# A change to a kernel

A Trainium2 kernel in raw Bass. Each change is traced through the code before it is run; then its result is given, and at the end why.

## The inputs

From the reference program:

~~~python
kernel_name = 'mk_conv_seq_d1_conv_nchw128_1b53e5'
~~~

The reference program's inputs, by name, type and shape:

~~~text
x: float32 [16, 128, 64, 64]
L0_conv_fc1_w: float32 [256, 128]
L0_conv_fc1_b: float32 [256]
L0_conv_dw_w: float32 [256, 1, 3, 3]
L0_conv_dw_b: float32 [256]
L0_conv_in_proj_w: float32 [512, 256]
L0_conv_in_proj_b: float32 [512]
L0_conv_x_proj_w: float32 [2, 48, 256]
L0_conv_dt_proj_w: float32 [2, 256, 16]
L0_conv_dt_proj_b: float32 [2, 256]
L0_conv_A_log: float32 [2, 256, 16]
L0_conv_Ds: float32 [2, 256]
L0_conv_out_norm_w: float32 [256]
L0_conv_out_norm_b: float32 [256]
L0_conv_out_proj_w: float32 [256, 256]
L0_conv_out_proj_b: float32 [256]
L0_conv_norm_w: float32 [256]
L0_conv_norm_b: float32 [256]
L0_conv_fc2_w: float32 [128, 256]
L0_conv_fc2_b: float32 [128]
~~~

## The kernel

This version passes the check below. Parts that the changes do not touch are left out, as marked.

~~~python
from contextlib import ExitStack
import numpy as np
import concourse.bass as bass
from concourse import mybir
ALU = mybir.AluOpType
ACT = mybir.ActivationFunctionType
F32 = mybir.dt.float32
BF16 = mybir.dt.bfloat16
IMAGES, DIM, H, W = 16, 128, 64, 64
P = 128
INNER, STATES, RANK, DIRS = 256, 16, 16, 2
HALVES = INNER // P
TOKENS = H * W
WIN = 512
WINS = TOKENS // WIN
BLOCKS = WIN // P
HALF = WIN // 2
PRES = TOKENS // HALF
ROWS = HALF // W
STEPS = DIRS * WINS
TAPS = 9
PARTS = 3
SPREAD = PARTS * STATES
C_AT, DT_AT = 64, 96
LOW = DT_AT + RANK
EPS = 1e-6
RING = 4
LAG = 3
CONV_SLOTS = range(7, 12)
CONV_CUTS = (0, 5, 10, 14, 17, 20)
C_PAIRS = 4
C_RING = 2 * C_PAIRS
LN_EXP_SET = "natural_log_exp_and_others"
SILU_SET = "silu_and_others"
class Step:
    def __init__(self, b, k, w, parity, first_image, last_image):
# ... lines 37 to 41 left out
        self.last = last_image and k == 1 and w0 == WINS - 1
        self.pre = not last_image
        self.pre_index = (b + 1) * PRES + k * WINS + w
# ... lines 45 to 57 left out
        if k == 1:
            self.post1 = w0 is None or w0 >= 1
            self.post2 = w0 is None or w0 >= 2
            self.p1 = b * WINS + w - 1
            self.p2 = b * WINS + w - 2
            self.p1_window, self.p2_window = w * -1 + WINS, w * -1 + (WINS + 1)
        else:
            self.post1 = w0 == 0 and not first_image
            self.post2 = w0 in (0, 1) and not first_image
            self.p1 = b * WINS - 1
            self.p1_window = 0
            self.p2 = b * WINS - 2 + w
            self.p2_window = 1 - w if w0 in (0, 1) else 0
def walk(engine, do_step):
    def image(b, first, last):
        for k in range(DIRS):
            head = WINS if first and k == 1 else 2
            for w in range(head):
                do_step(Step(b, k, w, w % 2, first, last))
            if head < WINS:
                with engine.Fori(1, WINS // 2 - 1) as j:
                    for par in range(2):
                        do_step(Step(b, k, 2 * j + par, par, first, last))
                for w in range(WINS - 2, WINS):
                    do_step(Step(b, k, w, w % 2, first, last))
    image(0, True, False)
    with engine.Fori(1, IMAGES - 1) as b:
        image(b, False, False)
    image(IMAGES - 1, False, True)
def blocks_of(window):
    if isinstance(window, int):
        return slice(window * BLOCKS, (window + 1) * BLOCKS)
    return bass.ds(window * BLOCKS, BLOCKS)
def wait(engine, sem, value):
    if isinstance(value, int) and value <= 0:
        return
    engine.wait_ge(sem, value)
def build(nc, d):
    ctx = ExitStack()
    with ctx:
        def sb(name, shape, dt=F32):
            return ctx.enter_context(nc.sbuf_tensor(name, shape, dt))
        def ps(name, shape):
            return ctx.enter_context(nc.psum_tensor(name, shape, F32))
        def sem(name):
            return ctx.enter_context(nc.semaphore(name))
        x_flat = d["x"].rearrange("b c h w -> b c (h w)")
        out_flat = d["out"].rearrange("b c h w -> b c (h w)")
        c_dram = nc.dram_tensor("c_scratch", (2, STATES, WIN), F32, kind="Internal").ap()
        xi_dram = nc.dram_tensor("xi_scratch", (IMAGES, P, HALVES, TOKENS), F32, kind="Internal").ap()
        z_dram = nc.dram_tensor("z_scratch", (IMAGES, P, HALVES, TOKENS), F32, kind="Internal").ap()
        ident = sb("ident", [P, P])
        select = sb("select", [SPREAD, STATES, P], BF16)
        minus = sb("minus", [SPREAD, 2, LOW], BF16)
        conv_w = sb("conv_w", [P, TAPS, INNER])
        edge_w = sb("edge_w", [TAPS + 1, INNER])
        in_w = sb("in_w", [P, HALVES, 2 * INNER])
        in_b = sb("in_b", [P, 2, HALVES])
# ... lines 116 to 119 left out
        A = sb("A", [P, DIRS, HALVES, STATES])
        D = sb("D", [P, DIRS, HALVES])
        D_sum = sb("D_sum", [P, HALVES])
        norm1_w = sb("norm1_w", [P, HALVES])
        norm1_b = sb("norm1_b", [P, HALVES])
        norm2_w = sb("norm2_w", [P, HALVES])
        norm2_b = sb("norm2_b", [P, HALVES])
        out_w = sb("out_w", [P, HALVES, INNER])
        out_b = sb("out_b", [1, INNER])
        fc2_w = sb("fc2_w", [P, HALVES, DIM])
        fc2_b = sb("fc2_b", [P, 1])
        minus_half = sb("minus_half", [P, BLOCKS])
        x_halo = sb("x_halo", [P, ROWS + 2, W + 2])
        edge_rows = sb("edge_rows", [TAPS + 1, HALF])
        hidden = sb("hidden", [P, HALVES, HALF])
        xi_out = sb("xi_out", [P, HALVES, HALF])
        z_out = sb("z_out", [P, HALVES, HALF])
        xi = [sb(f"xi{i}", [P, HALVES, WIN]) for i in range(2)]
        dt = [sb(f"dt{i}", [P, HALVES, WIN]) for i in range(2)]
        dtx = [sb(f"dtx{i}", [P, HALVES, WIN]) for i in range(2)]
        parts = [sb(f"parts{i}", [SPREAD, WIN], BF16) for i in range(2)]
        part_high = sb("part_high", [SPREAD, WIN], BF16)
        part_mid = sb("part_mid", [SPREAD, WIN], BF16)
# ... lines 143 to 152 left out
        yt = sb("yt", [P, BLOCKS, INNER])
        gated = sb("gated", [P, HALVES, WIN])
        z_in = sb("z_in", [P, HALVES, WIN])
        o = sb("o", [P, BLOCKS, INNER])
        o_t = sb("o_t", [P, HALVES, WIN])
# ... lines 158 to 165 left out
        minus_f32 = y0[0:SPREAD, STATES:STATES + 2, 0:LOW]
        dw_all = h[:, :, :, :].rearrange("p a b c -> p (a b c)")[:, 0:TAPS * INNER].rearrange("p (a b) -> p a b", a=TAPS)
        fc1_t = decay[:, 0, 0, 0:INNER]
        edge_scale = decay[0:TAPS + 1, 1, 0, 0:INNER]
        fc2_b_in = c_rows[:, 0, 0:1]
        b_bank = [ps(f"b_bank{i}", [P, WIN]) for i in range(2)]
        u_bank = [ps(f"u_bank{a}", [P, WIN]) for a in range(HALVES)]
        y_bank = ps("y_bank", [P, BLOCKS, INNER])
        post_bank = ps("post_bank", [P, WIN])
        pre_bank = ps("pre_bank", [P, WIN])
        z_banks = [post_bank, pre_bank]
        s_const = sem("constants_loaded")
        s_setup_dve = sem("setup_vector")
        s_setup_act = sem("setup_scalar")
        s_setup_pe = sem("setup_tensor")
        s_halo = sem("halo_loaded")
        s_xi_in = sem("xi_window_loaded")
        s_z_in = sem("z_window_loaded")
        s_x_in = sem("x_window_loaded")
        s_xi_st = sem("xi_stored")
        s_z_st = sem("z_stored")
        s_out_st = sem("output_stored")
        s_b = sem("b_broadcast")
        s_cst = sem("c_stored")
        s_c = [sem(f"c_pair{i}_loaded") for i in range(C_PAIRS)]
# ... lines 191 to 215 left out
        s_conv = sem("conv_ready")
# ... lines 217 to 228 left out
        s_g = sem("norm1_affine_done")
        s_gz = sem("gated_ready")
# ... lines 231 to 236 left out
        constants = [
            (ident[:, :], d["ident"]),
            (select_f32, d["select"].rearrange("r (j p) -> r j p", p=P)),
            (minus_f32, d["minus"].rearrange("r (i m) -> r i m", m=LOW)),
            (dw_all, d["dw_rep"].rearrange("p (t n) -> p t n", t=TAPS)),
            (fc1_t, d["fc1_t"]),
            (edge_w[:, :], d["edge_w"]),
            (edge_scale, d["edge_scale"]),
            (in_w[:, :, :], d["in_w_t"].rearrange("(a p) n -> p a n", p=P)),
# ... lines 246 to 248 left out
            (norm1_w[:, :], d["norm1_w"]),
            (norm1_b[:, :], d["norm1_b"]),
            (norm2_w[:, :], d["norm2_w"]),
            (norm2_b[:, :], d["norm2_b"]),
            (out_w[:, :, :], d["out_w_t"].rearrange("(a p) n -> p a n", p=P)),
            (out_b[:, :], d["out_b"]),
            (fc2_w[:, :, :], d["fc2_w_t"].rearrange("(a p) n -> p a n", p=P)),
            (fc2_b_in, d["fc2_b"]),
        ]
        SETUP_DVE = 9
        block = ctx.enter_context(nc.Block())
        @block.sync
        def _(sp):
            for where, what in constants:
                sp.dma_start(where, what).then_inc(s_const, 16)
            def ahead(*values):
                for v in values:
                    if isinstance(v, bass.AP):
                        sp.lower_ap_dma(v)
                    elif not isinstance(v, int):
                        sp.lower_val(v)
            def load_pre(q, b, hw):
                top, bottom = hw == 0, hw == PRES - 1
                inner = x_halo[:, :, 1:W + 1]
                if top:
                    pieces = [(0, 1, None), (1, ROWS + 2, 0)]
                elif bottom:
                    pieces = [(ROWS + 1, ROWS + 2, None), (0, ROWS + 1, hw * ROWS - 1)]
                else:
                    pieces = [(0, 2, hw * ROWS - 1), (2, ROWS + 2, hw * ROWS + 1)]
                src = [d["zero_row"].rearrange("p (r w) -> p r w", r=1) if row is None
                       else d["x"][b, :, row:row + hi - lo, :] for lo, hi, row in pieces]
                ahead(q, *src)
                wait(sp, s_conv, q)
                if isinstance(q, int) and q == 0:
                    sp.wait_ge(s_setup_dve, SETUP_DVE)
                for (lo, hi, _), rows in zip(pieces, src):
                    sp.dma_start(inner[:, lo:hi, :], rows).then_inc(s_halo, 16)
                sp.dma_start(edge_rows[:, :], d["edge_rows"][hw]).then_inc(s_halo, 16)
            def store_pre(q, b, hw):
                tok = slice(hw * HALF, (hw + 1) * HALF)
                xi_to, z_to = xi_dram[b, :, :, tok], z_dram[b, :, :, tok]
                ahead(q + 1, xi_to, z_to)
                wait(sp, s_xia, q + 1)
                sp.dma_start(xi_to, xi_out[:, :, :]).then_inc(s_xi_st, 16)
                wait(sp, s_za, q + 1)
                sp.dma_start(z_to, z_out[:, :, :]).then_inc(s_z_st, 16)
            def load_window(s1, b, k, win, par, skips=0):
                src = xi_dram[b, :, :, win * WIN:(win + 1) * WIN]
                stored = 16 * (b * PRES + 2 * win + 2)
                ahead(skips, stored, s1 - 1, 2 * s1, 2 * (s1 - 1), src)
                wait(sp, s_skip, skips)
                wait(sp, s_xi_st, stored)
                wait(sp, s_dtx, 2 * (s1 - 1))
                wait(sp, s_low, s1 - 1)
                wait(sp, s_lin, 2 * s1)
                sp.dma_start(xi[par][:, :, :], src).then_inc(s_xi_in, 16)
                sp.dma_start(low_w[:, :, :], d["low_w"][k].rearrange("(a p) n -> p a n", p=P)).then_inc(s_xi_in, 16)
                sp.dma_start(dt_w[DT_AT:LOW, :], d["dt_w_t"][k]).then_inc(s_xi_in, 16)
                sp.dma_start(dt_b[:, :], d["dt_b"][k]).then_inc(s_xi_in, 16)
            def load_z(p, b, win):
                src = z_dram[b, :, :, win * WIN:(win + 1) * WIN]
                stored = 16 * (b * PRES + 2 * win + 2)
                ahead(2 * p, stored, src)
                wait(sp, s_gz, 2 * p)
                wait(sp, s_z_st, stored)
                sp.dma_start(z_in[:, :, :], src).then_inc(s_z_in, 16)
            def load_x(p, b, win):
                src = x_flat[b, :, win * WIN:(win + 1) * WIN]
                ahead(p, src)
                wait(sp, s_res, p)
                sp.dma_start(x_in[:, :], src).then_inc(s_x_in, 16)
            def store_out(p, b, win):
                to = out_flat[b, :, win * WIN:(win + 1) * WIN]
                ahead(p + 1, to)
                wait(sp, s_res, p + 1)
                sp.dma_start(to, result[:, :]).then_inc(s_out_st, 16)
            load_pre(0, 0, 0)
            for hw in range(PRES):
                if hw + 1 < PRES:
                    load_pre(hw + 1, 0, hw + 1)
                store_pre(hw, 0, hw)
            load_window(0, 0, 0, 0, 0)
            def image(b, first, last):
                for i in range(STEPS):
                    k, w = divmod(i, WINS)
                    s = b * STEPS + i
                    q = (b + 1) * PRES + i
                    skips = b * WINS + max(0, i - WINS)
                    if i + 1 < STEPS:
                        k1, w1 = divmod(i + 1, WINS)
                        load_window(s + 1, b, k1, w1 if k1 == 0 else WINS - 1 - w1, (i + 1) % 2, skips)
                    elif not last:
                        load_window(s + 1, b + 1, 0, 0, 0, skips)
                    if k == 1 and w >= 1:
                        load_z(b * WINS + w - 1, b, WINS - w)
                    if k == 1 and w >= 2:
                        load_x(b * WINS + w - 2, b, WINS + 1 - w)
                    if not first and i == 0:
                        load_z(b * WINS - 1, b - 1, 0)
                    if not first and i < 2:
                        load_x(b * WINS - 2 + i, b - 1, 1 - i)
                    if not last:
                        load_pre(q, b + 1, i)
                    if i == 0:
                        if not first:
                            store_pre(q - 1, b, PRES - 1)
                    elif not last:
                        store_pre(q - 1, b + 1, i - 1)
                    if k == 1 and w >= 2:
                        store_out(b * WINS + w - 2, b, WINS + 1 - w)
                    if not first and i < 2:
                        store_out(b * WINS - 2 + i, b - 1, 1 - i)
            image(0, True, False)
            with sp.Fori(1, IMAGES - 1) as b:
                image(b, False, False)
            image(IMAGES - 1, False, True)
            end = IMAGES * WINS
            load_z(end - 1, IMAGES - 1, 0)
            for p in (end - 2, end - 1):
                load_x(p, IMAGES - 1, end - 1 - p)
                store_out(p, IMAGES - 1, end - 1 - p)
            sp.wait_ge(s_xi_st, 16 * IMAGES * PRES)
            sp.wait_ge(s_z_st, 16 * IMAGES * PRES)
            sp.wait_ge(s_out_st, 16 * end)
        @block.tensor
        def _(pe):
            mm = nc.tensor.matmul
            def turn(out, in_, start):
                return mm(out, in_, ident[:, :], is_transpose=True, start=start, stop=True, skip_group_check=True)
            pe.wait_ge(s_const, 16 * len(constants))
            for a in range(HALVES):
                last = mm(post_bank[:, 0:1], fc2_w[:, a, :], norm2_b[:, a:a + 1], start=(a == 0), stop=(a == HALVES - 1))
            last.then_inc(s_setup_pe, 1)
            def conv(q, lo, hi, bank=pre_bank):
                for i in range(lo, hi):
                    a, tap = divmod(i, TAPS + 1)
                    out = bank[:, a * HALF:(a + 1) * HALF]
                    if tap < TAPS:
                        dy, dx = divmod(tap, 3)
                        last = mm(out, conv_w[:, tap, a * P:(a + 1) * P], x_halo[:, dy:dy + ROWS, dx:dx + W],
                                  start=(tap == 0), stop=False)
                    else:
                        last = mm(out, edge_w[:, a * P:(a + 1) * P], edge_rows[:, :], start=False, stop=True)
                if hi == HALVES * (TAPS + 1):
                    last.then_inc(s_conv, 1)
            def in_proj(bank, base, a, done):
                out = bank[:, a * HALF:(a + 1) * HALF]
                cols = slice(base + a * P, base + (a + 1) * P)
                for c in range(HALVES):
                    last = mm(out, in_w[:, c, cols], hidden[:, c, :], start=(c == 0), stop=(c == HALVES - 1))
                if a == HALVES - 1:
                    last.then_inc(done, 1)
            def low_ranks(s1, par):
                pe.wait_ge(s_xi_in, 64 * (s1 + 1))
                for c in range(HALVES):
                    last = mm(pre_bank[0:LOW, :], low_w[:, c, :], xi[par][:, c, :], start=(c == 0), stop=(c == HALVES - 1))
                last.then_inc(s_low, 1)
            def subtract(s1, i):
                if i == 0:
                    pe.wait_ge(s_lowr, s1 + 1)
                    pe.wait_ge(s_high, s1 + 1)
                else:
                    pe.wait_ge(s_mid, s1 + 1)
                part = part_high if i == 0 else part_mid
                mm(pre_bank[0:LOW, :], minus[:, i, :], part[:, :], start=False, stop=True,
                   skip_group_check=True).then_inc(s_sub, 1)
            def dt_proj(s1, a):
                if a == 0:
                    pe.wait_ge(s_parts, s1 + 1)
                else:
                    pe.wait_ge(s_lin, 2 * s1 + 1)
                mm(pre_bank[:, :], dt_w[DT_AT:LOW, a * P:(a + 1) * P], low_rows[DT_AT:LOW, :],
                   start=True, stop=True).then_inc(s_dtp, 1)
            def spread_b(s, n, par):
                if n == 0:
                    pe.wait_ge(s_parts, s + 1)
                wait(pe, s_u0, s * STATES + n - 1)
                mm(b_bank[n % 2][:, :], select[:, n, :], parts[par][:, :], start=True, stop=True).then_inc(s_b, 1)
            def add_y(s, n, left, st):
                pe.wait_ge(s_hc, s * STATES + n + 1)
                if n == 0:
                    if left == 0:
                        pe.wait_ge(s_y0, st.kept_before + 1)
                    elif left == 1:
                        pe.wait_ge(s_yt, st.p1 + 1)
                for a in range(HALVES):
                    for j in range(BLOCKS):
                        last = turn(y_bank[:, j, a * P:(a + 1) * P], hc[:, n % RING, a, j * P:(j + 1) * P],
                                    start=(n == 0 and a == 0 and j % 2 == 0))
                last.then_inc(s_y, 1)
            def add_skip(count):
                pe.wait_ge(s_skip, count)
                for a in range(HALVES):
                    for j in range(BLOCKS):
                        last = turn(y_bank[:, j, a * P:(a + 1) * P], skip[:, a, j * P:(j + 1) * P], start=False)
                last.then_inc(s_skip_y, 1)
            def turn1(p, a):
                if a == 0:
                    pe.wait_ge(s_norm[0], p + 1)
                else:
                    pe.wait_ge(s_g, 2 * p + 1)
                for j in range(BLOCKS):
                    last = turn(post_bank[:, j * P:(j + 1) * P], yt[:, j, a * P:(a + 1) * P], start=True)
                last.then_inc(s_t1, 1)
            def out_proj(p, j):
                if j == 0:
                    pe.wait_ge(s_gz, 2 * p + 2)
                if j == 2:
                    pe.wait_ge(s_o, 2 * p + 1)
                out = post_bank[:, j % 2 * INNER:(j % 2 + 1) * INNER]
                for c in range(HALVES):
                    mm(out, gated[:, c, j * P:(j + 1) * P], out_w[:, c, :], start=(c == 0), stop=False)
                last = mm(out, ones[:, :], out_b[:, :], start=False, stop=True)
                if j % 2 == 1:
                    last.then_inc(s_op, 1)
            def turn2(p, a):
                if a == 0:
                    pe.wait_ge(s_norm[1], p + 1)
                else:
                    pe.wait_ge(s_ot, 2 * p + 1)
                for j in range(BLOCKS):
                    last = turn(post_bank[:, j * P:(j + 1) * P], o[:, j, a * P:(a + 1) * P], start=True)
                last.then_inc(s_t2, 1)
            def fc2(p):
                pe.wait_ge(s_ot, 2 * p + 2)
                for c in range(HALVES):
                    last = mm(post_bank[:, :], fc2_w[:, c, :], o_t[:, c, :], start=(c == 0), stop=(c == HALVES - 1))
                last.then_inc(s_fc2, 1)
            pe.wait_ge(s_setup_dve, SETUP_DVE)
            pe.wait_ge(s_setup_act, 3)
            def conv_alone(q, par):
                pe.wait_ge(s_halo, 48 * (q + 1))
                wait(pe, s_hid, q - 1)
                conv(q, 0, HALVES * (TAPS + 1), u_bank[par])
            def pre_alone(q, par):
                if not isinstance(q, int) or q + 1 < PRES:
                    conv_alone(q + 1, 1 - par)
                pe.wait_ge(s_hid, q + 1)
                wait(pe, s_xia, q - 1)
                wait(pe, s_za, q - 1)
                for a in range(HALVES):
                    in_proj(b_bank[par], 0, a, s_xip)
                for a in range(HALVES):
                    in_proj(z_banks[par], INNER, a, s_zp)
            conv_alone(0, 0)
            pre_alone(0, 0)
            pre_alone(1, 1)
            with pe.Fori(1, PRES // 2 - 1) as i:
                pre_alone(2 * i, 0)
                pre_alone(2 * i + 1, 1)
            pre_alone(PRES - 2, 0)
            pre_alone(PRES - 1, 1)
            pe.wait_ge(s_xia, PRES)
            pe.wait_ge(s_za, PRES)
            low_ranks(0, 0)
            subtract(0, 0)
# ... lines 506 to 509 left out
            def step(st):
                s, par, nxt = st.s, st.parity, 1 - st.parity
                for n in range(STATES):
# ... lines 513 to 516 left out
                    if not st.last:
                        if n == 1:
                            if st.finish:
                                pe.wait_ge(s_xia, st.pre_index)
                            low_ranks(s + 1, nxt)
                        if n in (2, 3):
                            subtract(s + 1, n - 2)
                        if n in (4, 5):
                            dt_proj(s + 1, n - 4)
                    if n == 3 and st.post2:
                        out_proj(st.p2, 1)
                    if n >= LAG:
                        add_y(s, n - LAG, st.left, st)
                    elif not st.first:
                        add_y(s - 1, STATES - LAG + n, None, st)
                    if n == 6 and st.k == 1:
                        add_skip(st.b * WINS + st.w + 1)
                    if st.pre:
                        if n == CONV_SLOTS[0]:
                            pe.wait_ge(s_halo, 48 * (st.pre_index + 1))
                            pe.wait_ge(s_lin, 2 * (s + 1) + 2)
                        if n in CONV_SLOTS:
                            i = n - CONV_SLOTS[0]
                            conv(st.pre_index, CONV_CUTS[i], CONV_CUTS[i + 1])
                        if n == 13:
                            pe.wait_ge(s_hid, st.pre_index + 1)
                        if n in (13, 14):
                            in_proj(pre_bank, 0, n - 13, s_xip)
                    if st.post2:
                        if n == 2:
                            if st.finish:
                                pe.wait_ge(s_za, st.pre_index)
                            out_proj(st.p2, 0)
                        if n in (4, 5):
                            out_proj(st.p2, n - 2)
                        if n == 10:
                            pe.wait_ge(s_o, 2 * st.p2 + 2)
                            turn2(st.p2, 0)
                        if n == 11:
                            turn2(st.p2, 1)
                        if n == 12:
                            fc2(st.p2)
                    if st.post1:
                        if n == 13:
                            if st.post2:
                                pe.wait_ge(s_res, st.p2 + 1)
                            elif st.finish:
                                pe.wait_ge(s_za, st.pre_index)
                            turn1(st.p1, 0)
                        if n == 14:
                            turn1(st.p1, 1)
                    if st.pre and n == 15:
                        if st.post1:
                            pe.wait_ge(s_g, 2 * st.p1 + 2)
                        elif st.post2:
                            pe.wait_ge(s_res, st.p2 + 1)
                        wait(pe, s_za, st.pre_index)
                        for a in range(HALVES):
                            in_proj(post_bank, INNER, a, s_zp)
# ... lines 576 to 592 left out
        def _(act):
# ... lines 594 to 598 left out
            nc.scalar.copy(minus[:, :, :], minus_f32).then_inc(s_setup_act, 1)
            def silu_in(to, bank, k, done):
                for a in range(HALVES):
                    last = run(to[:, a, :], bank[:, a * HALF:(a + 1) * HALF], ACT.Silu, bias=in_b[:, k, a:a + 1])
                last.then_inc(done, 1)
            def silu_hidden(q, bank=pre_bank):
                act.wait_ge(s_conv, q + 1)
                wait(act, s_zp, q)
                run(hidden[:, :, :], bank[:, :].rearrange("p (a n) -> p a n", a=HALVES), ACT.Silu).then_inc(s_hid, 1)
            def silu_xi_z(q, xi_bank=pre_bank, z_bank=post_bank):
                act.wait_ge(s_xip, q + 1)
                wait(act, s_xi_st, 16 * q)
                silu_in(xi_out, xi_bank, 0, s_xia)
                act.wait_ge(s_zp, q + 1)
                wait(act, s_z_st, 16 * q)
                silu_in(z_out, z_bank, 1, s_za)
            def split_high(s1, par):
                act.wait_ge(s_low, s1 + 1)
                wait(act, s_cst, 16 * s1)
                wait(act, s_dtp, 2 * s1)
                nc.scalar.copy(low_rows[C_AT:LOW, :], pre_bank[C_AT:LOW, :]).then_inc(s_lowr, 1)
                wait(act, s_sub, 2 * s1)
                nc.scalar.copy(part_high[:, :], pre_bank[0:SPREAD, :]).then_inc(s_high, 1)
                act.wait_ge(s_lowr, s1 + 1)
                for i in range(C_PAIRS):
                    wait(act, s_c[i], 32 * (s1 - 1))
                nc.scalar.dma_start(c_dram[par], low_rows[C_AT:C_AT + STATES, :]).then_inc(s_cst, 16)
            def split_mid(s1):
                act.wait_ge(s_sub, 2 * s1 + 1)
                nc.scalar.copy(part_mid[:, :], pre_bank[0:SPREAD, :]).then_inc(s_mid, 1)
            def split_low(s1, par):
                act.wait_ge(s_sub, 2 * s1 + 2)
                nc.scalar.copy(parts[par][:, :], pre_bank[0:SPREAD, :]).then_inc(s_parts, 1)
            def load_c(s1, par, m):
                act.wait_ge(s_cst, 16 * (s1 + 1))
                wait(act, s_hc, s1 * STATES + 2 * m + 2 - C_RING)
                at = 2 * (m % C_PAIRS)
                src = c_dram[par:par + 1, 2 * m:2 * m + 2, :].broadcast_to((P, 2, WIN))
                nc.scalar.dma_start(c_rows[:, at:at + 2, :], src).then_inc(s_c[m % C_PAIRS], 16)
            def dt_linear(s1, a):
                act.wait_ge(s_dtp, 2 * s1 + a + 1)
                if a == 0:
                    wait(act, s_dt, s1)
                run(dt_exp[:, a, :], pre_bank[:, :], ACT.Abs, bias=dt_b[:, a:a + 1]).then_inc(s_abs, 1)
                run(dt_lin[:, a, :], pre_bank[:, :], ACT.Relu, bias=dt_b[:, a:a + 1]).then_inc(s_lin, 1)
            def dt_softplus(s1):
                act.wait_ge(s_abs, 2 * s1 + 2)
                run(dt_exp[:, :, :], dt_exp[:, :, :], ACT.Exp, scale=-1.0).then_inc(s_e, 1)
                act.wait_ge(s_e, s1 + 1)
                run(dt_exp[:, :, :], dt_exp[:, :, :], ACT.Ln, bias=1.0).then_inc(s_ln, 1)
            def decays(st, n):
                s = st.s
                if n == 0:
                    act.wait_ge(s_dt, s + 1)
                wait(act, s_h, s * STATES + n - RING + 1)
                for a in range(HALVES):
                    last = run(decay[:, n % RING, a, :], dt[st.parity][:, a, :], ACT.Exp, scale=A[:, st.k, a, n:n + 1])
                last.then_inc(s_decay, 1)
            def affine1(p, a):
                act.wait_ge(s_t1, 2 * p + a + 1)
                run(gated[:, a, :], post_bank[:, :], ACT.Identity, bias=norm1_b[:, a:a + 1],
                    scale=norm1_w[:, a:a + 1]).then_inc(s_g, 1)
            def copy_o(p, a):
                act.wait_ge(s_op, 2 * p + a + 1)
                nc.scalar.copy(o[:, 2 * a:2 * a + 2, :], post_bank[:, :].rearrange("p (j n) -> p j n", j=2)).then_inc(s_o, 1)
            def copy_ot(p, a):
                act.wait_ge(s_t2, 2 * p + a + 1)
                if a == 0:
                    wait(act, s_fc2, p)
                nc.scalar.copy(o_t[:, a, :], post_bank[:, :]).then_inc(s_ot, 1)
            def normalize(i, buf, p):
                act.wait_ge(s_shift[i], p + 1)
                for j in range(BLOCKS):
                    last = run(buf[:, j, :], buf[:, j, :], ACT.Identity, bias=shift[i][:, j:j + 1], scale=rstd[i][:, j:j + 1])
                last.then_inc(s_norm[i], 1)
# ... lines 674 to 683 left out
            nc.scalar.preload_act_table_set(LN_EXP_SET)
            act.wait_ge(s_setup_dve, SETUP_DVE)
            split_high(0, 0)
            split_mid(0)
# ... lines 688 to 692 left out
            def step(st):
# ... lines 694 to 696 left out
                for n in range(STATES):
# ... lines 698 to 734 left out
                    if st.post2:
# ... lines 736 to 739 left out
                        if n == 11:
                            copy_ot(st.p2, 1)
                    if st.post1 and n == 8:
                        normalize(0, yt, st.p1)
                    if st.pre and n == 12:
                        nc.scalar.preload_act_table_set(SILU_SET)
                        silu_hidden(st.pre_index)
                        nc.scalar.preload_act_table_set(LN_EXP_SET)
                    if st.post1 and n in (13, 14):
                        affine1(st.p1, n - 13)
            walk(act, step)
            end = IMAGES * WINS
# ... lines 752 to 756 left out
                copy_o(p, 0)
                copy_o(p, 1)
                normalize(1, o, p)
                copy_ot(p, 0)
                copy_ot(p, 1)
        @block.vector
        def _(dve):
            V = nc.vector
            dve.wait_ge(s_const, 16 * len(constants))
            V.memset(x_halo[:, :, :], 0.0).then_inc(s_setup_dve, 1)
            V.memset(ones[:, :], 1.0).then_inc(s_setup_dve, 1)
            V.memset(minus_half[:, :], -0.5).then_inc(s_setup_dve, 1)
            V.tensor_tensor(conv_w[:, :, :], dw_all, fc1_t.rearrange("p (t n) -> p t n", t=1).broadcast_to((P, TAPS, INNER)),
                            ALU.mult).then_inc(s_setup_dve, 1)
            V.tensor_tensor(edge_w[:, :], edge_w[:, :], edge_scale, ALU.mult).then_inc(s_setup_dve, 1)
            V.tensor_tensor(D_sum[:, :], D[:, 0, :], D[:, 1, :], ALU.add).then_inc(s_setup_dve, 1)
            dve.wait_ge(s_setup_act, 1)
            V.tensor_scalar(A[:, :, :, :], A[:, :, :, :], -1.0, None, ALU.mult).then_inc(s_setup_dve, 1)
            dve.wait_ge(s_setup_pe, 1)
            V.tensor_tensor(fc2_b[:, :], post_bank[:, 0:1], fc2_b_in, ALU.add).then_inc(s_setup_dve, 1)
            V.tensor_tensor(fc2_w[:, :, :], fc2_w[:, :, :],
                            norm2_w[:, :].rearrange("p (a n) -> p a n", n=1).broadcast_to((P, HALVES, DIM)),
                            ALU.mult).then_inc(s_setup_dve, 1)
            dve.wait_ge(s_setup_dve, SETUP_DVE)
            def dt_sum(s1, par):
                dve.wait_ge(s_ln, s1 + 1)
                dve.wait_ge(s_lin, 2 * s1 + 2)
                V.tensor_tensor(dt[par][:, :, :], dt_exp[:, :, :], dt_lin[:, :, :], ALU.add).then_inc(s_dt, 1)
            def norm_stats(i, src, p):
                for j in range(BLOCKS):
                    V.bn_stats(stats[i][:, j, :], src[:, j, :]).then_inc(s_stat[i], 1)
            def norm_moments(i, p):
                dve.wait_ge(s_stat[i], BLOCKS * (p + 1))
                V.memset(var_eps[i][:, :], EPS).then_inc(s_ve[i], 1)
                for j in range(BLOCKS):
                    V.bn_aggr(moments[i][:, j, :], stats[i][:, j, :]).then_inc(s_mom[i], 1)
            def norm_var(i, p):
                dve.wait_ge(s_ve[i], 2 * p + 1)
                dve.wait_ge(s_mom[i], BLOCKS * (p + 1))
                V.tensor_tensor(var_eps[i][:, :], var_eps[i][:, :], moments[i][:, :, 1], ALU.add).then_inc(s_ve[i], 1)
            def norm_shift(i, p):
                dve.wait_ge(s_rstd[i], p + 1)
                wait(dve, s_norm[i], p)
                V.scalar_tensor_tensor(out=shift[i][:, :], in0=moments[i][:, :, 0], scalar=-1.0, in1=rstd[i][:, :],
                                       op0=ALU.mult, op1=ALU.mult).then_inc(s_shift[i], 1)
            def total_y(s, p, window):
                dve.wait_ge(s_y, s * STATES)
                dve.wait_ge(s_skip_y, p + 1)
                wait(dve, s_t1, 2 * p)
                dve.wait_ge(s_y0, p + 1)
                V.tensor_tensor(yt[:, :, :], y_bank[:, :, :], y0[:, blocks_of(window), :],
                                ALU.add).then_inc(s_yt, 1)
            def finish_out(p):
                dve.wait_ge(s_fc2, p + 1)
                dve.wait_ge(s_x_in, 16 * (p + 1))
                wait(dve, s_out_st, 16 * p)
                V.scalar_tensor_tensor(out=result[:, :], in0=post_bank[:, :], scalar=fc2_b[:, 0:1], in1=x_in[:, :],
                                       op0=ALU.add, op1=ALU.add).then_inc(s_res, 1)
            dt_sum(0, 0)
            def step(st):
# ... lines 817 to 819 left out
                def make_u(n, a, done):
                    V.tensor_tensor(u_bank[a][:, :], dtx[par][:, a, :], b_bank[n % 2][:, :], ALU.mult).then_inc(done, 1)
                def scan(n, a, done):
                    V.tensor_tensor_scan(h[:, n % RING, a, way], decay[:, n % RING, a, way], u_bank[a][:, way],
                                         0.0 if st.static_w == 0 else carry[:, n, a:a + 1],
                                         ALU.mult, ALU.add).then_inc(done, 1)
                def keep_carry(n, step_of):
                    dve.wait_ge(s_h, step_of * STATES + n + 1)
                    V.tensor_copy(carry[:, n - RING + 1:n + 1, :], h[:, :, :, end]).then_inc(s_carry, 1)
                kept = s * (STATES // RING - 1) + (st.b * DIRS + k) * (WINS - 1) + st.w
                for n in range(STATES):
# ... lines 831 to 861 left out
                    if st.post1:
                        if n == 2:
                            total_y(s, st.p1, st.p1_window)
                        if n == 4:
                            dve.wait_ge(s_yt, st.p1 + 1)
                            norm_stats(0, yt, st.p1)
                        if n == 5:
                            norm_var(0, st.p1)
                    if st.post2:
                        if n == 6:
                            dve.wait_ge(s_o, 2 * st.p2 + 2)
                            norm_stats(1, o, st.p2)
                        if n == 7:
                            norm_var(1, st.p2)
                        if n == 12:
                            finish_out(st.p2)
            walk(dve, step)
            end = IMAGES * WINS
# ... lines 880 to 889 left out
                norm_var(1, p)
                norm_shift(1, p)
                finish_out(p)
        @block.gpsimd
        def _(pool):
            G = nc.gpsimd
            def inverse_root(i, p):
                pool.wait_ge(s_ve[i], 2 * p + 2)
                G.tensor_tensor(rstd[i][:, :], var_eps[i][:, :], minus_half[:, :], ALU.pow).then_inc(s_rstd[i], 1)
            def gate(p, a):
                pool.wait_ge(s_g, 2 * p + 1 + a)
                pool.wait_ge(s_z_in, 16 * (p + 1))
                G.tensor_tensor(gated[:, a, :], gated[:, a, :], z_in[:, a, :], ALU.mult).then_inc(s_gz, 1)
            def dt_times_x(s1, par, a):
                if a == 0:
                    pool.wait_ge(s_xi_in, 64 * (s1 + 1))
                    pool.wait_ge(s_dt, s1 + 1)
                G.tensor_tensor(dtx[par][:, a, :], dt[par][:, a, :], xi[par][:, a, :], ALU.mult).then_inc(s_dtx, 1)
            pool.wait_ge(s_setup_dve, SETUP_DVE)
            for a in range(HALVES):
                dt_times_x(0, 0, a)
            def step(st):
                for n in range(STATES):
                    count = st.s * STATES + n
                    pool.wait_ge(s_h, count + 1)
                    if n % 2 == 0:
                        pool.wait_ge(s_c[n // 2 % C_PAIRS], 16 * (2 * st.s + n // C_RING + 1))
                    wait(pool, s_y, count - RING + 1)
                    G.tensor_tensor(hc[:, n % RING, :, :], h[:, n % RING, :, :],
                                    c_rows[:, n % C_RING, :].rearrange("p (a n) -> p a n", a=1).broadcast_to((P, HALVES, WIN)),
                                    ALU.mult).then_inc(s_hc, 1)
                    if st.post1 and n == 5:
                        inverse_root(0, st.p1)
                    if st.post2 and n == 7:
                        inverse_root(1, st.p2)
                    if not st.last and n in (10, 11):
                        dt_times_x(st.s + 1, 1 - st.parity, n - 10)
                    if st.post1 and n in (14, 15):
                        gate(st.p1, n - 14)
            walk(pool, step)
            end = IMAGES * WINS
            inverse_root(0, end - 1)
            for p in (end - 2, end - 1):
                if p == end - 1:
                    gate(p, 0)
                    gate(p, 1)
                inverse_root(1, p)
def edge_table():
    inside = np.ones((PRES, TAPS + 1, ROWS, W), np.float32)
    for tap in range(TAPS):
        dy, dx = divmod(tap, 3)
        if dy == 0:
            inside[0, tap, 0, :] = 0
        if dy == 2:
            inside[PRES - 1, tap, ROWS - 1, :] = 0
        if dx == 0:
            inside[:, tap, :, 0] = 0
        if dx == 2:
            inside[:, tap, :, W - 1] = 0
    return inside.reshape(PRES, TAPS + 1, HALF)
def select_table():
    table = np.zeros((SPREAD, STATES, P), np.float32)
    for r in range(SPREAD):
        table[r, r % STATES, :] = 1
    return table.reshape(SPREAD, STATES * P)
def minus_table():
    table = np.zeros((SPREAD, 2, LOW), np.float32)
    for i in range(2):
        for r in range((i + 1) * STATES, SPREAD):
            table[r, i, r] = -1
    return table.reshape(SPREAD, 2 * LOW)
def kernel(**inputs):
    import concourse.bacc as bacc
# ... lines 963 to 965 left out
    B, C = xw[:, RANK:RANK + STATES, :], xw[:, RANK + STATES:, :]
# ... lines 967 to 997 left out
    for name, a in arrays.items():
        a = np.ascontiguousarray(a)
        feed[f"in_{name}"] = a
        d[name] = nc.dram_tensor(f"in_{name}", a.shape, mybir.dt.from_np(a.dtype), kind="ExternalInput").ap()
    d["out"] = nc.dram_tensor("out_0", (IMAGES, DIM, H, W), F32, kind="ExternalOutput").ap()
# ... lines 1003 to 1006 left out
~~~

## The check

Each version is built for the chip and then run in the instruction-level simulator with its race detector on. The run must end, and the outputs must be finite and agree with the reference within bounds. A version can fail by a data race, a semaphore race, a deadlock, NaN or inf, wrong values, a read of memory that it has not written, or a refusal by the build. The simulator fills memory that was never written with NaN and refuses most reads of bytes that still belong to an earlier tile. The race detector takes semaphore waits and drains, with what follows from them, as order. Queue order serves between TensorE's matmuls and transposes, except in the row-tile case below; on another engine it does not order a compute instruction's write after an earlier compute instruction's read, whatever the distance. It also counts as data races, when nothing orders them, two engines on one PSUM bank and 32-partition quadrant, reads included; two matmuls from different row tiles of one tiling mode into one bank and quadrant; and two Pool instructions in which different Q7 cores both read or both write the same 16 partitions, the cores being counted from each operand's start partition. A wait on an engine's compute instruction covers its earlier compute instructions. Most reads of SBUF or PSUM bytes last written under another tensor's name are refused, padding included.

## Change 1, to the kernel above

~~~diff
--- before.py
+++ after.py
@@ -84,6 +84,8 @@
     with engine.Fori(1, IMAGES - 1) as b:
         image(b, False, False)
     image(IMAGES - 1, False, True)
+def halo_count(q, par):
+    return q * 24 + (48 - 24 * par)
 def blocks_of(window):
     if isinstance(window, int):
         return slice(window * BLOCKS, (window + 1) * BLOCKS)
@@ -129,8 +131,8 @@
         fc2_w = sb("fc2_w", [P, HALVES, DIM])
         fc2_b = sb("fc2_b", [P, 1])
         minus_half = sb("minus_half", [P, BLOCKS])
-        x_halo = sb("x_halo", [P, ROWS + 2, W + 2])
-        edge_rows = sb("edge_rows", [TAPS + 1, HALF])
+        x_halo = [sb(f"x_halo{i}", [P, ROWS + 2, W + 2]) for i in range(2)]
+        edge_rows = [sb(f"edge_rows{i}", [TAPS + 1, HALF]) for i in range(2)]
         hidden = sb("hidden", [P, HALVES, HALF])
         xi_out = sb("xi_out", [P, HALVES, HALF])
         z_out = sb("z_out", [P, HALVES, HALF])
@@ -178,7 +180,7 @@
         s_setup_dve = sem("setup_vector")
         s_setup_act = sem("setup_scalar")
         s_setup_pe = sem("setup_tensor")
-        s_halo = sem("halo_loaded")
+        s_halo = [sem(f"halo{i}_loaded") for i in range(2)]
         s_xi_in = sem("xi_window_loaded")
         s_z_in = sem("z_window_loaded")
         s_x_in = sem("x_window_loaded")
@@ -255,7 +257,7 @@
             (fc2_w[:, :, :], d["fc2_w_t"].rearrange("(a p) n -> p a n", p=P)),
             (fc2_b_in, d["fc2_b"]),
         ]
-        SETUP_DVE = 9
+        SETUP_DVE = 10
         block = ctx.enter_context(nc.Block())
         @block.sync
         def _(sp):
@@ -267,9 +269,9 @@
                         sp.lower_ap_dma(v)
                     elif not isinstance(v, int):
                         sp.lower_val(v)
-            def load_pre(q, b, hw):
+            def load_pre(q, b, hw, par):
                 top, bottom = hw == 0, hw == PRES - 1
-                inner = x_halo[:, :, 1:W + 1]
+                inner = x_halo[par][:, :, 1:W + 1]
                 if top:
                     pieces = [(0, 1, None), (1, ROWS + 2, 0)]
                 elif bottom:
@@ -278,13 +280,13 @@
                     pieces = [(0, 2, hw * ROWS - 1), (2, ROWS + 2, hw * ROWS + 1)]
                 src = [d["zero_row"].rearrange("p (r w) -> p r w", r=1) if row is None
                        else d["x"][b, :, row:row + hi - lo, :] for lo, hi, row in pieces]
-                ahead(q, *src)
-                wait(sp, s_conv, q)
+                ahead(q - 1, *src)
+                wait(sp, s_conv, q - 1)
                 if isinstance(q, int) and q == 0:
                     sp.wait_ge(s_setup_dve, SETUP_DVE)
                 for (lo, hi, _), rows in zip(pieces, src):
-                    sp.dma_start(inner[:, lo:hi, :], rows).then_inc(s_halo, 16)
-                sp.dma_start(edge_rows[:, :], d["edge_rows"][hw]).then_inc(s_halo, 16)
+                    sp.dma_start(inner[:, lo:hi, :], rows).then_inc(s_halo[par], 16)
+                sp.dma_start(edge_rows[par][:, :], d["edge_rows"][hw]).then_inc(s_halo[par], 16)
             def store_pre(q, b, hw):
                 tok = slice(hw * HALF, (hw + 1) * HALF)
                 xi_to, z_to = xi_dram[b, :, :, tok], z_dram[b, :, :, tok]
@@ -323,10 +325,11 @@
                 ahead(p + 1, to)
                 wait(sp, s_res, p + 1)
                 sp.dma_start(to, result[:, :]).then_inc(s_out_st, 16)
-            load_pre(0, 0, 0)
+            load_pre(0, 0, 0, 0)
+            load_pre(1, 0, 1, 1)
             for hw in range(PRES):
-                if hw + 1 < PRES:
-                    load_pre(hw + 1, 0, hw + 1)
+                if hw + 2 < PRES:
+                    load_pre(hw + 2, 0, hw + 2, hw % 2)
                 store_pre(hw, 0, hw)
             load_window(0, 0, 0, 0, 0)
             def image(b, first, last):
@@ -349,7 +352,7 @@
                     if not first and i < 2:
                         load_x(b * WINS - 2 + i, b - 1, 1 - i)
                     if not last:
-                        load_pre(q, b + 1, i)
+                        load_pre(q, b + 1, i, i % 2)
                     if i == 0:
                         if not first:
                             store_pre(q - 1, b, PRES - 1)
@@ -380,16 +383,16 @@
             for a in range(HALVES):
                 last = mm(post_bank[:, 0:1], fc2_w[:, a, :], norm2_b[:, a:a + 1], start=(a == 0), stop=(a == HALVES - 1))
             last.then_inc(s_setup_pe, 1)
-            def conv(q, lo, hi, bank=pre_bank):
+            def conv(q, par, lo, hi, bank=pre_bank):
                 for i in range(lo, hi):
                     a, tap = divmod(i, TAPS + 1)
                     out = bank[:, a * HALF:(a + 1) * HALF]
                     if tap < TAPS:
                         dy, dx = divmod(tap, 3)
-                        last = mm(out, conv_w[:, tap, a * P:(a + 1) * P], x_halo[:, dy:dy + ROWS, dx:dx + W],
+                        last = mm(out, conv_w[:, tap, a * P:(a + 1) * P], x_halo[par][:, dy:dy + ROWS, dx:dx + W],
                                   start=(tap == 0), stop=False)
                     else:
-                        last = mm(out, edge_w[:, a * P:(a + 1) * P], edge_rows[:, :], start=False, stop=True)
+                        last = mm(out, edge_w[:, a * P:(a + 1) * P], edge_rows[par][:, :], start=False, stop=True)
                 if hi == HALVES * (TAPS + 1):
                     last.then_inc(s_conv, 1)
             def in_proj(bank, base, a, done):
@@ -452,8 +455,8 @@
                     last = turn(post_bank[:, j * P:(j + 1) * P], yt[:, j, a * P:(a + 1) * P], start=True)
                 last.then_inc(s_t1, 1)
             def out_proj(p, j):
-                if j == 0:
-                    pe.wait_ge(s_gz, 2 * p + 2)
+                if j % 2 == 0:
+                    pe.wait_ge(s_gz, 2 * p + j // 2 + 1)
                 if j == 2:
                     pe.wait_ge(s_o, 2 * p + 1)
                 out = post_bank[:, j % 2 * INNER:(j % 2 + 1) * INNER]
@@ -478,9 +481,9 @@
             pe.wait_ge(s_setup_dve, SETUP_DVE)
             pe.wait_ge(s_setup_act, 3)
             def conv_alone(q, par):
-                pe.wait_ge(s_halo, 48 * (q + 1))
+                pe.wait_ge(s_halo[par], halo_count(q, par))
                 wait(pe, s_hid, q - 1)
-                conv(q, 0, HALVES * (TAPS + 1), u_bank[par])
+                conv(q, par, 0, HALVES * (TAPS + 1), u_bank[par])
             def pre_alone(q, par):
                 if not isinstance(q, int) or q + 1 < PRES:
                     conv_alone(q + 1, 1 - par)
@@ -533,11 +536,11 @@
                         add_skip(st.b * WINS + st.w + 1)
                     if st.pre:
                         if n == CONV_SLOTS[0]:
-                            pe.wait_ge(s_halo, 48 * (st.pre_index + 1))
+                            pe.wait_ge(s_halo[par], halo_count(st.pre_index, par))
                             pe.wait_ge(s_lin, 2 * (s + 1) + 2)
                         if n in CONV_SLOTS:
                             i = n - CONV_SLOTS[0]
-                            conv(st.pre_index, CONV_CUTS[i], CONV_CUTS[i + 1])
+                            conv(st.pre_index, par, CONV_CUTS[i], CONV_CUTS[i + 1])
                         if n == 13:
                             pe.wait_ge(s_hid, st.pre_index + 1)
                         if n in (13, 14):
@@ -763,7 +766,8 @@
         def _(dve):
             V = nc.vector
             dve.wait_ge(s_const, 16 * len(constants))
-            V.memset(x_halo[:, :, :], 0.0).then_inc(s_setup_dve, 1)
+            for x_rows in x_halo:
+                V.memset(x_rows[:, :, :], 0.0).then_inc(s_setup_dve, 1)
             V.memset(ones[:, :], 1.0).then_inc(s_setup_dve, 1)
             V.memset(minus_half[:, :], -0.5).then_inc(s_setup_dve, 1)
             V.tensor_tensor(conv_w[:, :, :], dw_all, fc1_t.rearrange("p (t n) -> p t n", t=1).broadcast_to((P, TAPS, INNER)),
@@ -896,10 +900,12 @@
             def inverse_root(i, p):
                 pool.wait_ge(s_ve[i], 2 * p + 2)
                 G.tensor_tensor(rstd[i][:, :], var_eps[i][:, :], minus_half[:, :], ALU.pow).then_inc(s_rstd[i], 1)
-            def gate(p, a):
-                pool.wait_ge(s_g, 2 * p + 1 + a)
-                pool.wait_ge(s_z_in, 16 * (p + 1))
-                G.tensor_tensor(gated[:, a, :], gated[:, a, :], z_in[:, a, :], ALU.mult).then_inc(s_gz, 1)
+            def gate(p, part):
+                if part == 0:
+                    pool.wait_ge(s_g, 2 * p + 2)
+                    pool.wait_ge(s_z_in, 16 * (p + 1))
+                tok = slice(part * HALF, (part + 1) * HALF)
+                G.tensor_tensor(gated[:, :, tok], gated[:, :, tok], z_in[:, :, tok], ALU.mult).then_inc(s_gz, 1)
             def dt_times_x(s1, par, a):
                 if a == 0:
                     pool.wait_ge(s_xi_in, 64 * (s1 + 1))
@@ -924,15 +930,17 @@
                         inverse_root(1, st.p2)
                     if not st.last and n in (10, 11):
                         dt_times_x(st.s + 1, 1 - st.parity, n - 10)
-                    if st.post1 and n in (14, 15):
-                        gate(st.p1, n - 14)
+                    if st.post2 and n == 1:
+                        gate(st.p2, 1)
+                    if st.post1 and n == 14:
+                        gate(st.p1, 0)
             walk(pool, step)
             end = IMAGES * WINS
             inverse_root(0, end - 1)
             for p in (end - 2, end - 1):
                 if p == end - 1:
                     gate(p, 0)
-                    gate(p, 1)
+                gate(p, 1)
                 inverse_root(1, p)
 def edge_table():
     inside = np.ones((PRES, TAPS + 1, ROWS, W), np.float32)
~~~

### Trace

1. The diff, hunk by hunk.
- `halo_count(q, par)` is new.
- `x_halo` and `edge_rows` become two buffers each, and `s_halo` two semaphores.
- `SETUP_DVE` goes from 9 to 10.
- `load_pre` takes `par`, writes `x_halo[par]` and `edge_rows[par]`, and waits `s_conv` at `q - 1`, formerly `q`.
- The first loads are issued two ahead, and `image` passes `i % 2`.
- `conv`, `conv_alone` and `step` select by `par`.
- `out_proj` waits `s_gz` at j = 0 and j = 2.
- Vector clears both halos.
- Pool's `gate` splits `gated` by token half and not by channel half. Part 1 moves to slot 1 of the next step, and the tail follows.

2. Halo counts. Each `load_pre` has two pieces in all three branches, plus the edge DMA: 3 × 16 = 48. Load q is load number q//2 + 1 of its parity. For par 0, `halo_count` gives 48, 96, 144 at q = 0, 2, 4. For par 1 it gives 24 + 24 = 48 at q = 1, 96 at q = 3, and 360 + 24 = 384 = 48 × 8 at q = 15. For q = 16, the first from `image`, it is 432 = 48 × 9. The counts are exact.

3. Parity agreement. The sync engine uses `i % 2` with q = (b+1)·16 + i. TensorE uses `st.parity` = w % 2 with q = (b+1)·16 + 8k + w. Since 16 and 8 are even, the two agree. In the opening, `load_pre(hw + 2, 0, hw + 2, hw % 2)` agrees too. `conv_alone(q + 1, 1 - par)` gives par 1 for q = 2i and par 0 for q = 2i + 1.

4. Can a load overwrite a halo still being read? Load q waits `s_conv` ≥ q - 1, so convolutions 0 to q-2 are complete, and q-2 is the previous user of that parity. The increment sits on the last matmul of the convolution, after its `edge_rows` read, and matmuls complete in program order. Loads 0 and 1 have no earlier reader. Load q = 16 waits 15, so convolution 14 is done.

5. Can two loads fill one `s_halo[par]` together? The Trainium skill's DMA page warns that two in-flight DMAs sharing a semaphore can satisfy a wait too early. Load q follows convolution q-2, which itself waited for the full 48 of load q-2. Only one load per semaphore is open.

6. Initial contents. Vector now has four memsets, conv_w, edge_w, D_sum, A, fc2_b and fc2_w: 4 + 6 = 10 increments, equal to `SETUP_DVE`. Load 0 waits for 10, and load 1 is issued after it by the same sequencer, so the zero borders of both halos precede their DMAs. TensorE waits 10 as well. No printed line waits on an intermediate value of that semaphore.

7. Does the shorter `s_conv` wait remove protection from later sync-engine DMAs? `store_pre` has its own `s_xia` and `s_za` waits; `load_window` has `s_dtx`, `s_low`, `s_lin` and `s_skip`; `load_z`, `load_x` and `store_out` wait on `s_gz` and `s_res`. Each buffer's readers are named there, so nothing relied on it.

8. The split gate against `out_proj`. Blocks j = 0, 1 read tokens 0..255 of both channel halves, which is part 0; j = 2, 3 read 256..511, part 1. The waits are 2p + 1 for j = 0 and 2p + 2 for j = 2, since j//2 + 1 is 1 and 2. Pool's writes to part 1 while TensorE reads part 0 touch disjoint bytes: 0..1023 and 2048..3071 against the remainder of the 4096.

9. `post_bank` at `out_proj(p, 0)`. The old wait 2p + 2 also meant that ScalarE had finished reading the bank in both `affine1` calls. The new 2p + 1 comes from `gate(p, 0)`, which now waits `s_g` ≥ 2p + 2, so both reads still precede the overwrite.

10. Can `affine1(p)` overwrite `gated` before `gate(p-1, 1)` ends? It waits `s_t1` from `turn1(p)`, which TensorE issues after `out_proj(p-1, 2)`, which waited for that gate. The later slot is covered. For `z_in`, `load_z(p)` waits `s_gz` ≥ 2p, both parts of p-1. Part 1 carries no wait of its own, but part 0 precedes it on Pool and held the sequencer until `z_in` and both affines were done.

11. Order of the `s_gz` increments. First image, k = 1: w = 1 slot 14 gives gate(0,0), count 1; w = 2 slot 1 gives gate(0,1), count 2; slot 14 gives gate(1,0), count 3. At w = 7, gate(6,0). Next image w = 0: gate(6,1), then gate(7,0); w = 1: gate(7,1), since p2 = 8b - 2 + 1. In the tail, end-2 runs part 1 only and end-1 runs both, reaching 2·end. No part is missed or doubled.

12. Does `gate(p, 0)` at slot 14 block a cycle, as it now waits for `affine1(p, 1)`? Pool has done hc 0..14 by then. `turn1(p, 1)` in TensorE's slot 14 follows `add_y(s, 11)`, which needs hc 11. ScalarE's decay waits concern `s_h`, and Vector can run up to RING states beyond Pool. A ScalarE wait for hc 15 between the two affines would close a cycle; only `load_c` waits on hc there, and its slots are in the omitted part of `step`. The printed lines show no such wait.

13. Does `load_z(p1)`, held until Pool slot 1, starve anything? `load_window(s+1)` is issued before it. `load_pre` is needed in slot 7 and is by now two ahead. Pool's hc 1 needs `s_h`, `s_c` and `add_y(s-1, 13)`, none behind that sync wait.

14. Tail. `inverse_root(0, end-1)` precedes `gate(end-2, 1)`. TensorE must then finish the last `add_y` calls before `out_proj(end-2, 2)`; its tail is left out. In the loop, the last `add_y` calls of a step precede `out_proj` of the next. The old Pool tail already put that root before `inverse_root(1, end-2)`, so finishing end-2 had the same predecessor.

15. Legality and space. Pool operands are SBUF, start at partition 0, and have three dimensions. Growth is 6·66·4 = 1584 plus 1024 bytes per partition; the total cannot be formed, but the printed buffers show no shortage. One semaphore is added.

16. Weighing. No fault follows from the printed lines. The riskiest access is `out_proj(p, 0)` overwriting `post_bank` after half the gate, closed by `pool.wait_ge(s_g, 2 * p + 2)`. The residual risk is a cycle through omitted slots or tails. The forecast is a pass.

Verdict before the run: it passes the check (chance of passing: 87 in 100).

### Result

The version passed the check.

## Why change 1 passed

A near version failed with a semaphore race:

~~~text
SemaphoreRace: PE (I-1475) waits for semaphore $104 halo_loaded >= 48, which can be met by SP (I-72) (incremented it to 16), SP (I-73) (incremented it to 32), SP (I-74) (incremented it to 48) and also by SP (I-75) (incremented it to 64), SP (I-76) (incremented it to 80), SP (I-77) (incremented it to 96): on hardware the wait may pass after either.
~~~

From that version to this one:

~~~diff
--- before.py
+++ after.py
@@ -85,4 +85,6 @@
         image(b, False, False)
     image(IMAGES - 1, False, True)
+def halo_count(q, par):
+    return q * 24 + (48 - 24 * par)
 def blocks_of(window):
     if isinstance(window, int):
@@ -179,5 +181,5 @@
         s_setup_act = sem("setup_scalar")
         s_setup_pe = sem("setup_tensor")
-        s_halo = sem("halo_loaded")
+        s_halo = [sem(f"halo{i}_loaded") for i in range(2)]
         s_xi_in = sem("xi_window_loaded")
         s_z_in = sem("z_window_loaded")
@@ -284,6 +286,6 @@
                     sp.wait_ge(s_setup_dve, SETUP_DVE)
                 for (lo, hi, _), rows in zip(pieces, src):
-                    sp.dma_start(inner[:, lo:hi, :], rows).then_inc(s_halo, 16)
-                sp.dma_start(edge_rows[par][:, :], d["edge_rows"][hw]).then_inc(s_halo, 16)
+                    sp.dma_start(inner[:, lo:hi, :], rows).then_inc(s_halo[par], 16)
+                sp.dma_start(edge_rows[par][:, :], d["edge_rows"][hw]).then_inc(s_halo[par], 16)
             def store_pre(q, b, hw):
                 tok = slice(hw * HALF, (hw + 1) * HALF)
@@ -480,5 +482,5 @@
             pe.wait_ge(s_setup_act, 3)
             def conv_alone(q, par):
-                pe.wait_ge(s_halo, 48 * (q + 1))
+                pe.wait_ge(s_halo[par], halo_count(q, par))
                 wait(pe, s_hid, q - 1)
                 conv(q, par, 0, HALVES * (TAPS + 1), u_bank[par])
@@ -535,5 +537,5 @@
                     if st.pre:
                         if n == CONV_SLOTS[0]:
-                            pe.wait_ge(s_halo, 48 * (st.pre_index + 1))
+                            pe.wait_ge(s_halo[par], halo_count(st.pre_index, par))
                             pe.wait_ge(s_lin, 2 * (s + 1) + 2)
                         if n in CONV_SLOTS:
~~~

The riskiest point is that halo loads now run two deep: `load_pre` waits `wait(sp, s_conv, q - 1)`, so load q+1 can be in flight while load q is. Each load is two row pieces plus `edge_rows`, 3 × 16 = 48.

In the near version both loads increment one `halo_loaded`. The message names SP I-72 to I-74 (16, 32, 48) and I-75 to I-77 (64, 80, 96): two loads, likely 0 and 1, either of which can meet PE's wait for 48. A convolution could then start on a halo that is not complete.

Here `.then_inc(s_halo[par], 16)` and `pe.wait_ge(s_halo[par], halo_count(q, par))` give each parity its own semaphore. Load q+2 of the same parity waits for `s_conv` ≥ q+1, so convolution q, which waited for its full 48, is finished. Only one load per semaphore is open. `halo_count` gives 48 at q = 0 and 1, 96 at 2 and 3, 384 at 15, 432 at 16, matching 48 per load.

The rule, from the message and the Trainium skill's DMA page: loads in flight together need separate semaphores, one per slot, when a wait counts only some of them; the three DMAs of one load may share one, since the wait is for all 48. In the kernel before the change, `wait(sp, s_conv, q)` kept a single load open, so one semaphore sufficed.

On a chip. No chip run of this version is shown, and a pass in the simulator leaves that open.

The trace in hindsight. Step 5 decided it, with step 2's counts and step 4's buffer reuse; the near version's message confirms the danger step 5 asked about.

Step 12 goes beyond the printed lines in "only `load_c` waits on hc there": `load_c` is the only printed ScalarE function with an `s_hc` wait, but the slots where ScalarE runs are partly left out, so "only" holds for printed lines alone, as the step itself partly grants.

Steps 12 and 14 rest on left-out lines of `step` and the tails; the pass settles both for deadlock in the simulator. Step 15's space total could not be formed; the build's acceptance settles it. Steps 8 to 11, on the split gate, recount correctly.

Step 13 is false in "is by now two ahead": only the opening issues loads ahead. In `image`, `load_pre(q, b + 1, i, i % 2)` has the q of step i's own convolution and is issued after that iteration's `load_z`, so it does sit behind the wait for Pool's slot 1. The conclusion still stands, because that gate comes before slot 7 and does not depend on the load.

To carry over. When a load is issued one buffer further ahead, check that each in-flight buffer whose load is waited for on its own has its own DMA semaphore, and that the next load on that semaphore waits for the consumer of the previous one.
